# A change to a kernel

A Trainium2 kernel in raw Bass for eight cores. Each change is traced through the code before it is run; then its result is given, and at the end why.

## The inputs

From the reference program:

~~~python
kernel_name = 'mk_prb_d1_jaxref_1024_7d342d'
def setup_inputs(seed: int = 0):
    np.random.seed(seed)
    _w = jnp.asarray
    def _L0_attn_setup():
        import jax, jax.numpy as jnp
        import numpy as np
        _PAIRS = [(0, 1), (0, 2), (0, 3), (1, 2), (1, 3), (2, 3)]
        _J6 = jnp.array([[0, 0, 0, 0, 0, 1], [0, 0, 0, 0, -1, 0], [0, 0, 0, 1, 0, 0], [0, 0, 1, 0, 0, 0], [0, -1, 0, 0, 0, 0], [1, 0, 0, 0, 0, 0]], dtype=jnp.float32)
        _SCALE = 6.0 ** (-0.5)
        def exterior(p1, p2):
            parts = [p1[..., i] * p2[..., j] - p1[..., j] * p2[..., i] for i, j in _PAIRS]
            L = jnp.stack(parts, axis=-1)
            n = jnp.maximum(jnp.linalg.norm(L, axis=-1, keepdims=True), 1e-12)
            return L / n
        key = jax.random.key(seed)
        ks = jax.random.split(key, 9)
        B, T, D, H = (2, 2048, 1024, 16)
        s = D ** (-0.5)
        return {'x': jax.random.normal(ks[0], (B, T, D), dtype=jnp.float32), 'W1_q': jax.random.normal(ks[1], (4 * H, D), dtype=jnp.float32) * s, 'W2_q': jax.random.normal(ks[2], (4 * H, D), dtype=jnp.float32) * s, 'W1_k': jax.random.normal(ks[3], (4 * H, D), dtype=jnp.float32) * s, 'W2_k': jax.random.normal(ks[4], (4 * H, D), dtype=jnp.float32) * s, 'W_v': jax.random.normal(ks[5], (D, D), dtype=jnp.float32) * s, 'b_v': jnp.zeros((D,), dtype=jnp.float32), 'W_out': jax.random.normal(ks[6], (D, D), dtype=jnp.float32) * s, 'b_out': jnp.zeros((D,), dtype=jnp.float32)}
    _L0_attn_in = _L0_attn_setup()
    def _L0_ffn_setup():
        import jax, jax.numpy as jnp
        import numpy as np
        OUT_FEATURES = 512
        IN_FEATURES = 512
        def _unfold_tt(G1, G2):
            W = jnp.einsum('abcd,cefg->abefdg', G1, G2)
            return W.reshape(OUT_FEATURES, IN_FEATURES)
        key = jax.random.key(seed)
        ks = jax.random.split(key, 5)
        std = np.sqrt(2.0 / IN_FEATURES).astype(np.float32)
        x = jax.random.normal(ks[0], (8, 4096, 2 * IN_FEATURES), dtype=jnp.float32)
        G1_R = jax.random.uniform(ks[1], (1, 32, 4, 32), jnp.float32, -std, std)
        G2_R = jax.random.uniform(ks[2], (4, 16, 1, 16), jnp.float32, -std, std)
        G1_I = jax.random.uniform(ks[3], (1, 32, 4, 32), jnp.float32, -std, std)
        G2_I = jax.random.uniform(ks[4], (4, 16, 1, 16), jnp.float32, -std, std)
        bias_real = jnp.zeros((OUT_FEATURES,), jnp.float32)
        bias_imag = jnp.zeros((OUT_FEATURES,), jnp.float32)
        return {'x': x, 'G1_R': G1_R, 'G2_R': G2_R, 'G1_I': G1_I, 'G2_I': G2_I, 'bias_real': bias_real, 'bias_imag': bias_imag}
    _L0_ffn_in = _L0_ffn_setup()
    _d = {
        "L0_attn_x": _L0_attn_in["x"],
        "L0_attn_W1_q": _L0_attn_in["W1_q"],
        "L0_attn_W2_q": _L0_attn_in["W2_q"],
        "L0_attn_W1_k": _L0_attn_in["W1_k"],
        "L0_attn_W2_k": _L0_attn_in["W2_k"],
        "L0_attn_W_v": _L0_attn_in["W_v"],
        "L0_attn_b_v": _L0_attn_in["b_v"],
        "L0_attn_W_out": _L0_attn_in["W_out"],
        "L0_attn_b_out": _L0_attn_in["b_out"],
        "L0_ffn_G1_R": _L0_ffn_in["G1_R"],
        "L0_ffn_G2_R": _L0_ffn_in["G2_R"],
        "L0_ffn_G1_I": _L0_ffn_in["G1_I"],
        "L0_ffn_G2_I": _L0_ffn_in["G2_I"],
        "L0_ffn_bias_real": _L0_ffn_in["bias_real"],
        "L0_ffn_bias_imag": _L0_ffn_in["bias_imag"],
    }
    _x0 = _d["L0_attn_x"]
    _d["L0_attn_x"] = jax.random.normal(jax.random.fold_in(jax.random.key(seed), 1), (32, 2048, 1024), dtype=_x0.dtype)
    del _x0
    return _d
~~~

## The kernel

This version passes the check below. Lines that stand in the diff are not repeated here, as marked.

~~~python
import numpy as np
from collections import deque
from contextlib import ExitStack
import concourse.bass as bass
import concourse.mybir as mybir
from concourse.bass import AP
from concourse.bass_utils import run_bass_kernel_spmd
F32 = mybir.dt.float32
BF16 = mybir.dt.bfloat16
AF = mybir.ActivationFunctionType
OP = mybir.AluOpType
AX = mybir.AxisListType
NB = 4
T = 2048
D = 1024
H = 16
CH = 4
NCH = 4
RING = 20
SCALE = 6.0 ** (-0.5)
LN2 = 0.6931471805599453
COMP = [3, 2, 0, 1]
class Sem:
    def __init__(self, stack, nc, name):
        self.h = stack.enter_context(nc.semaphore(name))
        self.n = 0
        self.had = {}
    def inc(self, instr, k=1):
        instr.then_inc(self.h, k)
        self.n += k
        return self.n
    def wait(self, eng, n):
        if n > self.had.get(id(eng), 0):
            eng.wait_ge(self.h, n)
            self.had[id(eng)] = n
def view(t, off, dims, p0=0, np_=128):
    a = t[:]
    row = a.ap[0][0]
    return AP(a.tensor, a.offset + p0 * row + off, [[row, np_]] + [list(d) for d in dims])
def dview(a, off, dims):
    return AP(a.tensor, a.offset + off, [list(d) for d in dims])
def build(nb=NB):
    nc = bass.Bass("TRN2", target_bir_lowering=False, dynamic_dma_scratch_size=4096)
    def din(name, shape):
        return nc.dram_tensor(name, list(shape), F32, kind="ExternalInput").ap()
    x_d = din("x", [nb * T, D])
    wqk_d = din("wqkT", [D, 256])
    wv_d = din("wvT", [D, D])
    wo_d = din("woP", [D, D])
# ... lines 50 to 60 stand in the diff
        return st.enter_context(nc.sbuf_tensor(name, [128, cols], dtype))
    with st:
        wqk = sb("wqk", 8 * 256, BF16)
        wv = sb("wv", 8 * 1024, BF16)
        wo = sb("wo", 8 * 1024, BF16)
        wr = sb("wr", 4 * 512, BF16)
        wi = sb("wi", 4 * 512, BF16)
        wn = sb("wn", 4 * 512, BF16)
        xnT = [sb(f"xnT{i}", CH * 1024, BF16) for i in range(4)]
        vt = sb("vt", RING * 1024, BF16)
        fk = sb("fk", RING * 512, BF16)
        fq = [sb(f"fq{i}", 4 * 512, BF16) for i in range(2)]
        oT = [sb(f"oT{i}", 8 * 512, BF16) for i in range(2)]
        ex = [sb(f"ex{i}", 4 * 512, BF16) for i in range(3)]
        xst = [sb(f"xst{i}", D, F32) for i in range(3)]
        xb = [sb(f"xb{i}", D, F32) for i in range(2)]
        xnb = [sb(f"xnb{i}", D, BF16) for i in range(2)]
        fpad = sb("fpad", 2 * 1024, BF16)
        qks = sb("qks", 8 * 96, F32)
        ua = sb("ua", 4 * 96, F32)
        ub = sb("ub", 4 * 96, F32)
        n2 = sb("n2", 64, F32)
        rn = sb("rn", 64, F32)
# ... lines 84 to 94 stand in the diff
            return st.enter_context(nc.psum_tensor(name, [128, cols], F32))
        S = ps("S", 2048)
        OA = ps("OA", 512)
        OB = ps("OB", 512)
        DN = ps("DN", 512)
        F = ps("F", 512)
# ... lines 101 to 107 stand in the diff
        d_f = sem("f")
        d_xb = [sem(f"xb{i}") for i in range(2)]
        d_y = [sem(f"y{i}") for i in range(2)]
# ... lines 111 to 124 stand in the diff
        acc_free = [0, 0]
# ... lines 126 to 150 stand in the diff
                vS.wait(SY, x_used[s])
                d_x[s].inc(SY.dma_start(xst[s][:], x_d[t * 128:(t + 1) * 128, :]), 16)
        def ln_stats(t):
            s, q = t % 3, stat[t % 2]
            d_x[s].wait(VE, 16 * (t // 3 + 1))
# ... lines 156 to 212 stand in the diff
                return view(qks, v * 96 + slot * 16, [[192, 4], [16, 3], [1, 16]])
            def one3(v):
                return view(qks, v * 96, [[192, 4], [0, 3], [1, 16]])
            def first(t, half):
                return view(t, half * 48, [[96, 4], [1, 48]])
            def first3(t, half):
                return view(t, half * 48, [[96, 4], [16, 3], [1, 16]])
            def products():
                vS.wait(VE, f_tok)
                vS.inc(VE.tensor_tensor(first(ua, 0), plane(0, 2, 3), plane(1, 3, 3), OP.mult))
                vS.inc(VE.tensor_tensor(first(ub, 0), plane(0, 3, 3), plane(1, 2, 3), OP.mult))
                vS.inc(VE.tensor_tensor(first3(ua, 1), plane3(0, 1), one3(1), OP.mult))
                vS.inc(VE.tensor_tensor(first3(ub, 1), one3(0), plane3(1, 1), OP.mult))
            def squares():
                vS.wait(VE, vS.n)
                vS.inc(VE.tensor_tensor(ua[:], ua[:], ub[:], OP.subtract))
                vS.wait(VE, vS.n)
                vS.inc(VE.tensor_tensor(ub[:], ua[:], ua[:], OP.mult))
            got = []
            def norms():
                vS.wait(VE, vS.n)
                vS.inc(VE.tensor_reduce(view(n2, 0, [[16, 4], [1, 16]]),
# ... lines 235 to 248 stand in the diff
                    return view(ua, off, [[192, 2], [1, 16], [16, n]])
                def rnb(side, n):
                    return view(rn, side * 16, [[32, 2], [1, 16], [0, n]])
                vS.inc(VE.tensor_tensor(heads(0, 6), comps(0, 6), rnb(0, 6), OP.mult))
# ... lines 253 to 261 stand in the diff
                for j in range(2):
                    t = t0 + j
                    d_f.inc(SY.dma_start_transpose(
                        view(fq[c % 2], (t % CH) * 128, [[512, 4], [1, 128]]),
                        fpad[:, j * 1024:j * 1024 + 512]), 16)
# ... lines 267 to 281 stand in the diff
                                start=(kc == 0), stop=(kc == 7))
                if kc == 7:
                    tS.inc(ins)
                yield 1.0
            tS.wait(VE, tS.n)
# ... lines 287 to 295 stand in the diff
            if t < 2:
                vS.wait(SY, outb_in[0])
            d_xb[s].inc(SY.dma_start(xb[s][:], x_d[t * 128:(t + 1) * 128, :]), 16)
            d_xb[s].wait(GE, d_xb[s].n)
            vS.wait(GE, outb_in[0])
            for h in range(2):
# ... lines 302 to 311 stand in the diff
                          start=(kc == 0), stop=False)
                yield 1.0
            vS.wait(TE, o_in[c])
            d_wo.wait(TE, 64)
            for gs in range(8):
                o = gs * 512 + (t % CH) * 128
                ins = TE.matmul(F[:], oT[c % 2][:, o:o + 128],
                                wo[:, gs * 1024 + half * 512:gs * 1024 + half * 512 + 512],
                                start=False, stop=(gs == 7))
                if gs == 7:
                    tS.inc(ins)
                yield 1.0
            tS.wait(VE, tS.n)
# ... lines 325 to 379 stand in the diff
                                    start=(k == 0), stop=(k == 15))
                    if k == 15:
                        tS.inc(ins)
                    yield 1.0
                cols = slice(half * 512, half * 512 + 512)
                d_b.wait(VE, 32)
# ... lines 386 to 427 stand in the diff
                sS.wait(TE, acc_free[1])
            e = ex[i % 3]
            for part, acc in enumerate((OA, OB, DN)):
                for m in range(4):
                    o = (t % RING) * 1024 + (4 * g + m) * 64 + part * 32
                    ins = TE.matmul(acc[32 * m:32 * m + 32, off:512],
                                    ones[:, 0:32] if part == 2 else vt[:, o:o + 32],
# ... lines 435 to 571 stand in the diff
        for s in range(2):
            d_y[s].wait(SY, d_y[s].n)
    return nc
def kernel(L0_attn_x, L0_attn_W1_q, L0_attn_W2_q, L0_attn_W1_k, L0_attn_W2_k,
           L0_attn_W_v, L0_attn_b_v, L0_attn_W_out, L0_attn_b_out,
           L0_ffn_G1_R, L0_ffn_G2_R, L0_ffn_G1_I, L0_ffn_G2_I,
           L0_ffn_bias_real, L0_ffn_bias_imag):
    def f32(a):
        return np.asarray(a, dtype=np.float32)
    x = np.ascontiguousarray(f32(L0_attn_x))
    sides = [(f32(L0_attn_W1_q), f32(L0_attn_W2_q)), (f32(L0_attn_W1_k), f32(L0_attn_W2_k))]
    cols = [m.reshape(H, 4, D)[:, i, :] for side in sides for m in side for i in COMP]
    wqkT = np.ascontiguousarray(np.concatenate(cols, axis=0).T)
    wvT = np.ascontiguousarray(f32(L0_attn_W_v).T)
    feat = np.array([(4 * g + m) * 64 + s * 32 + d
                     for g in range(4) for s in range(2) for m in range(4) for d in range(32)])
    woP = np.ascontiguousarray(f32(L0_attn_W_out).T[feat])
# ... lines 589 to 603 stand in the diff
        m = dict(shared)
        m["x"] = np.ascontiguousarray(x[core * NB:(core + 1) * NB].reshape(NB * T, D))
        in_maps.append(m)
    res = run_bass_kernel_spmd(nc, in_maps, core_ids=list(range(8)))
    return np.concatenate([np.asarray(r["y"], dtype=np.float32).reshape(NB, T, D) for r in res.results], axis=0)
~~~

## The check

Each version is built for the chip and then run in the instruction-level simulator with its race detector on. The run must end, and the outputs must be finite and agree with the reference within bounds. A version can fail by a data race, a semaphore race, a deadlock, NaN or inf, wrong values, a read of memory that it has not written, or a refusal by the build. The simulator fills memory that was never written with NaN and refuses most reads of bytes that still belong to an earlier tile. The race detector takes semaphore waits and drains, with what follows from them, as order. Queue order serves between TensorE's matmuls and transposes, except in the row-tile case below; on another engine it does not order a compute instruction's write after an earlier compute instruction's read, whatever the distance. It also counts as data races, when nothing orders them, two engines on one PSUM bank and 32-partition quadrant, reads included; two matmuls from different row tiles of one tiling mode into one bank and quadrant; and two Pool instructions in which different Q7 cores both read or both write the same 16 partitions, the cores being counted from each operand's start partition. A wait on an engine's compute instruction covers its earlier compute instructions. Most reads of SBUF or PSUM bytes last written under another tensor's name are refused, padding included.

## Change 1, to the kernel above

~~~diff
--- before.py
+++ after.py
@@ -50,11 +50,9 @@
     bv_d = din("bvP", [128, 8])
     bout_d = din("bout", [D])
     bri_d = din("bri", [D])
-    g1_d = din("g1t", [2, 128, 32])
-    g2_d = din("g2c", [2, 4, 256])
-    del_d = din("c_delta", [128, 32])
-    tri_d = din("c_tri", [128, 128])
-    cv_d = din("c_vec", [128, 2])
+    g1_d = din("g1x", [2, 32, 128])
+    g2_d = din("g2x", [2, 16, 64])
+    tri_d = din("c_tri", [128, 256])
     y_d = nc.dram_tensor("y", [nb * T, D], F32, kind="ExternalOutput").ap()
     st = ExitStack()
     def sb(name, cols, dtype):
@@ -84,11 +82,9 @@
         stat = [sb(f"stat{i}", 16, F32) for i in range(2)]
         rden = sb("rden", 512, F32)
         outb = sb("outb", D, F32)
-        tri = sb("tri", 128, BF16)
+        tri = sb("tri", 256, BF16)
         ones = sb("ones", 32, BF16)
         cvec = sb("cvec", 2, F32)
-        delta = sb("delta", 32, F32)
-        g1s = sb("g1s", 64, F32)
         bvs = sb("bvs", 8, F32)
         bvh = sb("bvh", 16, BF16)
         def ps(name, cols):
@@ -101,7 +97,8 @@
         def sem(name):
             return Sem(st, nc, "sem_" + name)
         tS, vS, sS, gS = sem("t"), sem("v"), sem("s"), sem("g")
-        d_wqk, d_wv, d_wo, d_c = sem("wqk"), sem("wv"), sem("wo"), sem("c")
+        d_wqk, d_wo, d_c = sem("wqk"), sem("wo"), sem("c")
+        d_wv = [sem(f"wv{i}") for i in range(2)]
         d_tri, d_g2, d_b = sem("tri"), sem("g2"), sem("b")
         d_x = [sem(f"x{i}") for i in range(3)]
         d_xt = [sem(f"xt{i}") for i in range(2)]
@@ -111,14 +108,17 @@
         TE, VE, SE, GE, SY = nc.tensor, nc.vector, nc.scalar, nc.gpsimd, nc.sync
         NT = nb * T // 128
         NC = NT // CH
-        f_free = [("v", 0)]
+        f_free = [0]
         x_used = [0, 0, 0]
         xt_in = {}
+        xnb_free = [None, None]
         xt_used = {}
         f_in = {}
+        fpad_free = [None]
         v_in = {}
         o_in = {}
         o_used = {}
+        q_used = [0, 0]
         kv_used = {}
         s_free = [0, 0]
         ex_free = [0, 0, 0]
@@ -126,25 +126,28 @@
         xb_in = [0, 0]
         outb_in = [0]
         ffn_in = [0]
-        for i in range(3):
-            d_x[i].inc(SY.dma_start(xst[i][:], x_d[i * 128:(i + 1) * 128, :]), 16)
-        d_c.inc(SY.dma_start(cvec[:], cv_d), 16)
-        d_c.inc(SY.dma_start(delta[:], del_d), 16)
-        d_c.inc(SY.dma_start(bvs[:], bv_d), 16)
-        for ri in range(2):
-            d_c.inc(SY.dma_start(g1s[:, ri * 32:(ri + 1) * 32], g1_d[ri]), 16)
-        g2s = [xb[0][:, 0:256], xb[0][:, 256:512]]
+        def wait_for(eng, token):
+            if token is not None:
+                token[0].wait(eng, token[1])
+        ident = tri[:, 128:256]
+        d_tri.inc(GE.dma_start(tri[:], tri_d), 16)
         d_wqk.inc(GE.dma_start(view(wqk, 0, [[256, 8], [1, 256]]),
                                dview(wqk_d, 0, [[256, 128], [128 * 256, 8], [1, 256]])), 16)
-        d_tri.inc(GE.dma_start(tri[:], tri_d), 16)
-        for q in range(4):
-            d_wv.inc(GE.dma_start(view(wv, q * 2048, [[1024, 2], [1, 1024]]),
-                                  dview(wv_d, q * 256 * 1024, [[1024, 128], [128 * 1024, 2], [1, 1024]])), 16)
+        for half in range(2):
+            for q in range(2):
+                d_wv[half].inc(GE.dma_start(view(wv, q * 4096 + half * 512, [[1024, 4], [1, 512]]),
+                                            dview(wv_d, q * 512 * 1024 + half * 512,
+                                                  [[1024, 128], [128 * 1024, 4], [1, 512]])), 16)
         for q in range(4):
             d_wo.inc(GE.dma_start(view(wo, q * 2048, [[1024, 2], [1, 1024]]),
                                   dview(wo_d, q * 256 * 1024, [[1024, 128], [128 * 1024, 2], [1, 1024]])), 16)
+        for i in range(3):
+            d_x[i].inc(SY.dma_start(xst[i][:], x_d[i * 128:(i + 1) * 128, :]), 16)
+        vS.inc(VE.memset(cvec[:, 0:1], 1e-5))
+        vS.inc(VE.memset(cvec[:, 1:2], 20 * LN2))
         vS.inc(VE.memset(ones[:], 1.0))
         vS.inc(VE.memset(fpad[:], 0.0))
+        consts = vS.n
         def load_x(t):
             s = t % 3
             if t >= 3:
@@ -156,57 +159,90 @@
             vS.inc(VE.bn_stats(q[:, 0:6], xst[s][:, 0:512]))
             vS.inc(VE.bn_stats(q[:, 6:12], xst[s][:, 512:1024]))
             vS.wait(VE, vS.n)
-            vS.inc(VE.bn_aggr(q[:, 12:14], q[:, 0:12]))
-            vS.wait(SE, vS.n)
-            d_c.wait(SE, 80)
+            return vS.inc(VE.bn_aggr(q[:, 12:14], q[:, 0:12]))
+        def ln_rstd(t, stats):
+            q = stat[t % 2]
+            vS.wait(SE, max(stats, consts))
             sS.inc(SE.activation(q[:, 14:15], q[:, 13:14], AF.Ln, bias=cvec[:, 0:1]))
             sS.wait(SE, sS.n)
-            sS.inc(SE.activation(q[:, 15:16], q[:, 14:15], AF.Exp, scale=-0.5))
-            return sS.n
-        def ln_apply(t, rstd):
+            return sS.inc(SE.activation(q[:, 15:16], q[:, 14:15], AF.Exp, scale=-0.5))
+        def ln_apply(t, rstd, on_pe=False):
             s, q, u = t % 3, stat[t % 2], t % 2
             c = t // CH
             sS.wait(VE, rstd)
-            if t >= 2:
-                d_xt[u].wait(VE, 16 * (t // 2))
+            wait_for(VE, xnb_free[u])
             x_used[s] = vS.inc(VE.tensor_scalar(xnb[u][:], xst[s][:], q[:, 12:13], q[:, 15:16],
                                                 OP.subtract, OP.mult))
+            if on_pe:
+                transpose_x(t)
+                return
             vS.wait(SY, x_used[s])
             if c >= 4:
                 tS.wait(SY, xt_used[c - 4])
             dst = view(xnT[c % 4], (t % CH) * 1024, [[128, 8], [1, 128]])
-            xt_in[t] = (u, d_xt[u].inc(SY.dma_start_transpose(dst, xnb[u][:]), 16))
-        def ln_pieces(t):
+            xt_in[t] = xnb_free[u] = (d_xt[u], d_xt[u].inc(SY.dma_start_transpose(dst, xnb[u][:]), 16))
+        def ln_pieces(t, then):
             got = []
-            return [lambda: got.append(ln_stats(t)), lambda: ln_apply(t, got[0])]
-        def wait_f():
-            eng, n = f_free[0]
-            (vS if eng == "v" else sS).wait(TE, n)
+            def apply():
+                ln_apply(t, got[1])
+                then()
+            return [("v", lambda: got.append(ln_stats(t))),
+                    ("s", lambda: got.append(ln_rstd(t, got[0]))),
+                    ("v", apply)]
+        def transpose_pe(p, blocks):
+            sS.wait(TE, s_free[p])
+            d_tri.wait(TE, 16)
+            for k, blk in enumerate(blocks):
+                ins = TE.matmul(S[:, p * 1024 + k * 128:p * 1024 + (k + 1) * 128], blk, ident,
+                                start=True, stop=True)
+            return tS.inc(ins)
+        def transpose_x(t):
+            p, u = t % 2, t % 2
+            vS.wait(TE, x_used[t % 3])
+            mm = transpose_pe(p, [xnb[u][:, k * 128:(k + 1) * 128] for k in range(8)])
+            xnb_free[u] = (tS, mm)
+            tS.wait(SE, mm)
+            o = (t % CH) * 1024
+            s_free[p] = sS.inc(SE.activation(xnT[t // CH][:, o:o + 1024], S[:, p * 1024:(p + 1) * 1024],
+                                             AF.Copy))
+            xt_in[t] = (sS, sS.n)
+        def transpose_features(t0):
+            for j in range(2):
+                t, p = t0 + j, j
+                mm = transpose_pe(p, [fpad[:, j * 1024 + k * 128:j * 1024 + (k + 1) * 128] for k in range(8)])
+                tS.wait(SE, mm)
+                sS.inc(SE.activation(view(fq[0], t * 128, [[512, 4], [1, 128]]),
+                                     view(S, p * 1024, [[128, 4], [1, 128]]), AF.Copy))
+                s_free[p] = sS.inc(SE.activation(fk[:, t * 512:t * 512 + 512],
+                                                 S[:, p * 1024 + 512:(p + 1) * 1024], AF.Copy))
+            fpad_free[0] = (tS, mm)
+            f_in[t0 // 2] = (sS, sS.n)
         def xnT_of(t, kc):
             o = (t % CH) * 1024 + kc * 128
             return xnT[(t // CH) % 4][:, o:o + 128]
-        def qk_unit(c, p, bg):
+        def evicted(n):
+            f_free[0] = n
+            background()
+        def qk_unit(c, p, on_pe=False):
             t0 = c * CH + 2 * p
             d_wqk.wait(TE, 16)
-            wait_f()
+            vS.wait(TE, f_free[0])
             for j in range(2):
-                u, n = xt_in[t0 + j]
-                d_xt[u].wait(TE, n)
+                wait_for(TE, xt_in[t0 + j])
                 for kc in range(8):
                     ins = TE.matmul(F[:, j * 256:(j + 1) * 256], xnT_of(t0 + j, kc),
                                     wqk[:, kc * 256:(kc + 1) * 256], start=(kc == 0), stop=(kc == 7))
                     if (j, kc) == (1, 7):
                         tS.inc(ins)
                     yield 0.5
-            mm = tS.n
-            while bg:
-                bg.popleft()()
-            tS.wait(VE, mm)
+            while ext:
+                ext.popleft()[1]()
+            tS.wait(VE, tS.n)
             vS.inc(VE.tensor_copy(view(qks, 0, [[96, 8], [1, 64]]), view(F, 0, [[64, 8], [1, 64]])))
-            f_free[0] = ("v", vS.inc(VE.tensor_copy(view(qks, 64, [[96, 8], [1, 32]]),
-                                                    view(F, 16, [[64, 8], [1, 32]]))))
-            bg.extend(exterior_pieces(t0))
-        def exterior_pieces(t0):
+            n = vS.inc(VE.tensor_copy(view(qks, 64, [[96, 8], [1, 32]]), view(F, 16, [[64, 8], [1, 32]])))
+            ext.extend(exterior_pieces(t0, on_pe))
+            evicted(n)
+        def exterior_pieces(t0, on_pe=False):
             def plane(v, slot, n):
                 return view(qks, v * 96 + slot * 16, [[192, 4], [1, n * 16]])
             def plane3(v, slot):
@@ -235,14 +271,15 @@
                                         view(ub, 0, [[96, 4], [1, 16], [16, 6]]), AX.X, OP.add))
                 vS.wait(VE, vS.n)
                 vS.inc(VE.tensor_scalar(n2[:], n2[:], 1e-24, None, OP.max))
-                vS.wait(SE, vS.n)
-                d_c.wait(SE, 80)
+                got.append(vS.n)
+            def rsqrt():
+                vS.wait(SE, max(got[0], consts))
                 sS.inc(SE.activation(rn[:], n2[:], AF.Ln, scale=2.0 ** 40))
                 sS.wait(SE, sS.n)
                 got.append(sS.inc(SE.activation(rn[:], rn[:], AF.Exp, scale=-0.5, bias=cvec[:, 1:2])))
             def scale():
-                sS.wait(VE, got[0])
-                d_f.wait(VE, d_f.n)
+                sS.wait(VE, got[1])
+                wait_for(VE, fpad_free[0])
                 def heads(off, n):
                     return (view(fpad, off, [[1024, 2], [32, 16], [1, n]]))
                 def comps(off, n):
@@ -253,9 +290,12 @@
                 vS.inc(VE.tensor_tensor(heads(512, 3), comps(96 + 48, 3), rnb(1, 3), OP.mult))
                 vS.inc(VE.tensor_tensor(heads(515, 3), comps(96, 3), rnb(1, 3), OP.mult))
                 c = t0 // CH
+                if on_pe:
+                    vS.wait(TE, vS.n)
+                    transpose_features(t0)
+                    return
                 vS.wait(SY, vS.n)
-                if c >= 2:
-                    tS.wait(SY, o_used_before_q[c % 2])
+                tS.wait(SY, q_used[c % 2])
                 b = t0 // 16
                 if b >= 1:
                     tS.wait(SY, kv_used[b - 1] if t0 % 16 >= CH else kv_used.get(b - 2, 0))
@@ -267,15 +307,13 @@
                     d_f.inc(SY.dma_start_transpose(
                         view(fk, (t % RING) * 512, [[128, 4], [1, 128]]),
                         fpad[:, j * 1024 + 512:j * 1024 + 1024]), 16)
-                f_in[t0 // 2] = d_f.n
+                f_in[t0 // 2] = fpad_free[0] = (d_f, d_f.n)
             f_tok = vS.n
-            return [products, squares, norms, scale]
-        o_used_before_q = [0, 0]
+            return [("v", products), ("v", squares), ("v", norms), ("s", rsqrt), ("v", scale)]
         def v_unit(t, half):
-            u, n = xt_in[t]
-            d_xt[u].wait(TE, n)
-            d_wv.wait(TE, 64)
-            wait_f()
+            wait_for(TE, xt_in[t])
+            d_wv[half].wait(TE, 32)
+            vS.wait(TE, f_free[0])
             for kc in range(8):
                 ins = TE.matmul(F[:], xnT_of(t, kc),
                                 wv[:, kc * 1024 + half * 512:kc * 1024 + half * 512 + 512],
@@ -287,9 +325,11 @@
             b = t // 16
             if b >= 1:
                 tS.wait(VE, kv_used[b - 1] if t % 16 >= CH else kv_used.get(b - 2, 0))
+            if t == 2 * CH:
+                gS.wait(VE, ffn_in[0])
             o = (t % RING) * 1024 + half * 512
             v_in[t, half] = vS.inc(VE.tensor_copy(vt[:, o:o + 512], F[:]))
-            f_free[0] = ("v", v_in[t, half])
+            evicted(v_in[t, half])
         def load_xb(t):
             s = t % 2
             d_y[s].wait(SY, 16 * (t // 2))
@@ -302,10 +342,10 @@
                 gS.inc(GE.tensor_tensor(xb[s][:, h * 512:(h + 1) * 512], xb[s][:, h * 512:(h + 1) * 512],
                                         outb[:, h * 512:(h + 1) * 512], OP.add))
             xb_in[s] = gS.n
-        def out_unit(t, half, later):
+        def out_unit(t, half):
             c, s = t // CH, t % 2
-            vS.wait(TE, ffn_in[0])
-            wait_f()
+            gS.wait(TE, ffn_in[0])
+            vS.wait(TE, f_free[0])
             for kc in range(8):
                 w = (wr, wi)[half] if kc < 4 else (wn, wr)[half]
                 TE.matmul(F[:], xnT_of(t, kc), w[:, (kc % 4) * 512:(kc % 4) * 512 + 512],
@@ -325,55 +365,54 @@
             xt_used[c] = o_used[c] = tS.n
             gS.wait(VE, xb_in[s])
             cols = slice(half * 512, half * 512 + 512)
-            f_free[0] = ("v", vS.inc(VE.tensor_tensor(xb[s][:, cols], F[:], xb[s][:, cols], OP.add)))
+            n = vS.inc(VE.tensor_tensor(xb[s][:, cols], F[:], xb[s][:, cols], OP.add))
             if half == 1:
                 vS.wait(SY, vS.n)
                 d_y[s].inc(SY.dma_start(y_d[t * 128:(t + 1) * 128, :], xb[s][:]), 16)
                 if t + 2 < NT:
                     later.append(lambda: load_xb(t + 2))
-        def ffn_unit(ri, j):
-            eb = oT[1][:].bitcast(F32)
-            d_c.wait(VE, 80)
-            d_g2.wait(VE, 32)
-            tS.wait(VE, ffn_mm[0])
-            for h in range(2):
-                vS.inc(VE.tensor_tensor(
-                    dview(eb, h * 1024, [eb.ap[0], [128, 8], [16, 8], [1, 16]]),
-                    view(delta, j * 8, [[0, 8], [1, 8], [0, 16]]),
-                    view(xb[0], ri * 256 + h * 128, [[16, 8], [0, 8], [1, 16]]), OP.mult))
-            vS.wait(TE, vS.n)
-            wait_f()
-            for e in range(16):
-                ins = TE.matmul(F[:, e * 32:(e + 1) * 32], eb[:, e * 128:(e + 1) * 128],
-                                g1s[:, ri * 32:(ri + 1) * 32], start=True, stop=True)
-                if e == 15:
-                    ffn_mm[0] = tS.inc(ins)
-                yield 0.5
-            tS.wait(VE, tS.n)
-            src = view(F, 0, [[1, 32], [32, 16]])
-            dst = (wr, wi)[ri]
-            vS.inc(VE.tensor_copy(view(dst, j * 512, [[16, 32], [1, 16]]), src))
-            if ri == 1:
-                vS.inc(VE.tensor_scalar(view(wn, j * 512, [[16, 32], [1, 16]]), src, -1.0, None, OP.mult))
-            f_free[0] = ("v", vS.n)
-            ffn_in[0] = vS.n
-        ffn_mm = [0]
+            evicted(n)
+        def ffn_weights():
+            fb = vt[:].bitcast(F32)
+            g1o, g2o, to = 8 * 512, 8 * 512 + 1024, 8 * 512 + 1536
+            def fview(off, dims):
+                return dview(fb, off, [list(fb.ap[0])] + dims)
+            for ri in range(2):
+                for j in range(4):
+                    d_g2.inc(SY.dma_start(fview(g1o + (ri * 4 + j) * 128, [[1, 128]]),
+                                          dview(g1_d[ri], j * 8 * 128, [[128, 8], [0, 16], [1, 128]])), 16)
+                d_g2.inc(SY.dma_start(fview(g2o + ri * 64, [[1, 64]]),
+                                      dview(g2_d[ri], 0, [[0, 8], [64, 16], [1, 64]])), 16)
+            d_g2.wait(GE, d_g2.n)
+            for ri in range(2):
+                for j in range(4):
+                    for c in range(4):
+                        a = fview(g1o + (ri * 4 + j) * 128 + c * 32, [[1, 32], [0, 16]])
+                        b = fview(g2o + ri * 64 + c * 16, [[0, 32], [1, 16]])
+                        if c > 0:
+                            gS.inc(GE.tensor_tensor(fview(to + 512, [[16, 32], [1, 16]]), a, b, OP.mult))
+                            gS.wait(GE, gS.n)
+                            dst = fview(to, [[1, 512]]) if c < 3 else (wr, wi)[ri][:, j * 512:(j + 1) * 512]
+                            gS.inc(GE.tensor_tensor(dst, fview(to, [[1, 512]]), fview(to + 512, [[1, 512]]),
+                                                    OP.add))
+                        else:
+                            gS.inc(GE.tensor_tensor(fview(to, [[16, 32], [1, 16]]), a, b, OP.mult))
+                        gS.wait(GE, gS.n)
+            ffn_in[0] = gS.inc(GE.tensor_scalar(wn[:], wi[:], -1.0, None, OP.mult))
         def bias_unit():
-            d_c.wait(VE, 80)
+            d_c.wait(VE, 16)
             vS.inc(VE.tensor_copy(bvh[:, 0:8], bvs[:]))
             vS.wait(VE, vS.n)
             vS.inc(VE.tensor_tensor(bvh[:, 8:16], bvs[:], bvh[:, 0:8], OP.subtract))
             vS.wait(VE, vS.n)
             vS.inc(VE.tensor_copy(view(vt, 18 * 1024, [[128, 16], [1, 128]]), view(bvh, 0, [[1, 16], [0, 128]])))
             tok = vS.n
-            vS.wait(GE, ffn_in[0])
-            tS.wait(GE, ffn_mm[0])
             for s, src in enumerate((bout_d, bri_d)):
                 d_b.inc(GE.dma_start(xb[s][:], dview(src, 0, [[0, 128], [1, 1024]])), 16)
             d_wo.wait(TE, 64)
             vS.wait(TE, tok)
             for half in range(2):
-                wait_f()
+                vS.wait(TE, f_free[0])
                 for k in range(16):
                     ins = TE.matmul(F[:], vt[:, 18 * 1024 + k * 128:18 * 1024 + k * 128 + 128],
                                     wo[:, (k % 8) * 1024 + half * 512:(k % 8) * 1024 + half * 512 + 512],
@@ -386,42 +425,50 @@
                 vS.inc(VE.tensor_tensor(outb[:, cols], xb[0][:, cols], xb[1][:, cols], OP.add))
                 tS.wait(VE, tS.n)
                 vS.wait(VE, vS.n)
-                f_free[0] = ("v", vS.inc(VE.tensor_tensor(outb[:, cols], F[:], outb[:, cols], OP.add)))
+                evicted(vS.inc(VE.tensor_tensor(outb[:, cols], F[:], outb[:, cols], OP.add)))
             outb_in[0] = vS.n
             load_xb(0)
             load_xb(1)
-        def scores(i, c, g, kt, pair):
+        def shape(c, kt):
+            return max(kt - 4 * (c % NCH), 0) * 128
+        def scores(c, g, kt):
             b, w = c // NCH, c % NCH
             t = 16 * b + kt
-            off = max(kt - 4 * w, 0) * 128
-            sS.wait(TE, s_free[pair])
-            d_f.wait(TE, f_in[max(t // 2, (16 * b + 4 * w + 3) // 2)])
-            for j in range(2):
-                m = 2 * pair + j
+            off = shape(c, kt)
+            sS.wait(TE, max(s_free))
+            wait_for(TE, f_in[max(t // 2, (16 * b + 4 * w + 3) // 2)])
+            for m in range(4):
+                o = (t % RING) * 512 + g * 128
                 ins = TE.matmul(S[:, m * 512 + off:(m + 1) * 512],
-                                fk[32 * m:32 * m + 6, (t % RING) * 512 + g * 128:(t % RING) * 512 + g * 128 + 128],
+                                fk[32 * m:32 * m + 6, o:o + 128],
                                 fq[c % 2][32 * m:32 * m + 6, g * 512 + off:(g + 1) * 512],
                                 start=True, stop=True, tile_position=(32 * m, 0))
-            o_used_before_q[c % 2] = tS.inc(ins)
-            tS.wait(SE, tS.n)
+                if m % 2 == 1:
+                    tS.inc(ins)
+            q_used[c % 2] = tS.n
+        def exps(i, c, kt, mm, part):
+            off = shape(c, kt)
+            m, n = (2 * part, 2) if part is not None else (0, 4)
+            tS.wait(SE, mm)
             tS.wait(SE, ex_free[i % 3])
-            e = ex[i % 3]
-            dims = [[512, 2], [1, 512 - off]]
-            s_free[pair] = sS.inc(SE.activation(view(e, pair * 1024 + off, dims),
-                                                view(S, pair * 1024 + off, dims), AF.Exp, scale=SCALE))
-            tok = ("s", sS.n)
-            if pair == 1 and kt >= 4 * w:
-                sS.wait(VE, sS.n)
-                d_tri.wait(VE, 16)
-                blk = view(e, off, [[512, 4], [1, 128]])
-                tok = ("v", vS.inc(VE.tensor_tensor(blk, blk, view(tri, 0, [[0, 4], [1, 128]]), OP.mult)))
-            return tok
+            dims = [[512, n], [1, 512 - off]]
+            k = sS.inc(SE.activation(view(ex[i % 3], m * 512 + off, dims),
+                                     view(S, m * 512 + off, dims), AF.Exp, scale=SCALE))
+            if part in (0, None):
+                s_free[0] = k
+            if part in (1, None):
+                s_free[1] = k
+        def mask(i, c, g, kt, tok):
+            sS.wait(VE, tok[1])
+            d_tri.wait(VE, 16)
+            blk = view(ex[i % 3], shape(c, kt), [[512, 4], [1, 128]])
+            return (vS, vS.inc(VE.tensor_tensor(blk, blk, view(tri, 0, [[0, 4], [1, 128]]), OP.mult)))
         def sums(i, c, g, kt, tok):
             b, w = c // NCH, c % NCH
             t = 16 * b + kt
             last = 4 * w + 3
-            off = max(kt - 4 * w, 0) * 128
-            (sS if tok[0] == "s" else vS).wait(TE, tok[1])
+            off = shape(c, kt)
+            wait_for(TE, tok)
             vS.wait(TE, v_in[t, g // 2])
             if kt == 0:
                 vS.wait(TE, acc_free[0])
@@ -435,137 +482,146 @@
                                     e[:, m * 512 + off:(m + 1) * 512],
                                     start=(kt == 0), stop=(kt == last), tile_position=(0, 32 * m))
             ex_free[i % 3] = tS.inc(ins)
-            if kt == last:
-                normalize(c, g)
-        def normalize(c, g):
+            if kt == last and g == 3 and w == NCH - 1:
+                kv_used[b] = tS.n
+        def reciprocals():
             tS.wait(SE, tS.n)
             vS.wait(SE, acc_free[0])
             acc_free[1] = sS.inc(SE.activation(rden[:], DN[:], AF.Ln))
             sS.wait(SE, sS.n)
-            sS.inc(SE.activation(rden[:], rden[:], AF.Exp, scale=-1.0))
-            sS.wait(VE, sS.n)
+            return sS.inc(SE.activation(rden[:], rden[:], AF.Exp, scale=-1.0))
+        def normalize(c, g, mm, r):
+            tS.wait(VE, mm)
+            sS.wait(VE, r)
             tS.wait(VE, o_used.get(c - 2, 0))
-            if c == 1:
-                tS.wait(VE, ffn_mm[0])
             for part, acc in enumerate((OA, OB)):
                 o = (2 * g + part) * 512
                 vS.inc(VE.tensor_tensor(oT[c % 2][:, o:o + 512], acc[:], rden[:], OP.mult))
             acc_free[0] = vS.n
             if g == 3:
                 o_in[c] = vS.n
-                if c % NCH == NCH - 1:
-                    kv_used[c // NCH] = tS.n
-        for ri in range(2):
-            d_g2.inc(SY.dma_start(xb[0][:, ri * 256:(ri + 1) * 256],
-                                  dview(g2_d[ri], 0, [[256, 4], [0, 32], [1, 256]])), 16)
-        d_tri.wait(TE, 16)
-        vS.wait(TE, 2)
-        bg = deque()
+        ext = deque()
+        lns = deque()
         later = deque()
-        for t in range(CH):
-            for piece in ln_pieces(t):
+        def background():
+            lanes = [lane for lane in (ext, lns) if lane]
+            for lane in lanes:
+                kind, piece = lane.popleft()
                 piece()
-            load_x(t + 3)
+                if kind == "v":
+                    return
+        vS.wait(TE, consts)
+        d_c.inc(SY.dma_start(bvs[:], bv_d), 16)
+        def ln_group(tiles):
+            ready = {}
+            for k, t in enumerate(tiles):
+                ready[t] = ln_rstd(t, ln_stats(t))
+                if k > 0:
+                    ln_apply(tiles[k - 1], ready[tiles[k - 1]], True)
+                    load_x(tiles[k - 1] + 3)
+            ln_apply(tiles[-1], ready[tiles[-1]], True)
+            load_x(tiles[-1] + 3)
+        ln_group(range(CH))
         for p in range(2):
-            for _ in qk_unit(0, p, bg):
+            for _ in qk_unit(0, p, True):
                 pass
-            while bg:
-                bg.popleft()()
-        for t in range(CH):
-            for half in range(2):
+            while ext:
+                ext.popleft()[1]()
+        ffn_weights()
+        ln_group(range(CH, 2 * CH))
+        for half in range(2):
+            for t in range(CH):
                 for _ in v_unit(t, half):
                     pass
-            for piece in ln_pieces(CH + t):
-                piece()
-            if CH + t + 3 < NT:
-                load_x(CH + t + 3)
-        pend = None
+        def chunk_units(c):
+            nxt, prev = c + 1, c - 1
+            qk = [qk_unit(nxt, p) for p in range(2)] if nxt < NC else []
+            vs = [v_unit(nxt * CH + t, h) for t in range(CH) for h in range(2)] if nxt < NC else []
+            if c == 0:
+                outs = [bias_unit()]
+            else:
+                outs = [out_unit(prev * CH + t, h) for t in range(CH) for h in range(2)]
+            cost = 8.0 * len(qk) + 8.0 * len(vs) + (32.0 if c == 0 else 16.0 * len(outs))
+            units = deque()
+            if qk:
+                units.extend([qk[0], vs[0], vs[1]])
+            rest = deque(vs[2:])
+            for k, o in enumerate(outs):
+                units.append(o)
+                if rest:
+                    units.append(rest.popleft())
+                if k == 1 or len(outs) == 1:
+                    units.extend(qk[1:])
+            units.extend(rest)
+            return units, cost
+        pend = deque()
+        ends = deque()
         i = 0
+        BOUND = 14.0
+        def pull(units, state, target):
+            while units and state[0] < target:
+                try:
+                    state[0] += next(units[0])
+                except StopIteration:
+                    units.popleft()
+                    return
+        def finish_sums(p):
+            sums(*p)
+            _, c, g, kt, _ = p
+            if kt == 4 * (c % NCH) + 3:
+                mm = tS.n
+                ends.append((c, g, mm, reciprocals()))
         for c in range(NC):
             w = c % NCH
-            units = deque()
-            cost = 0.0
-            proj = deque()
-            outs = deque()
-            if c + 1 < NC:
-                for p in range(2):
-                    units.append(qk_unit(c + 1, p, bg))
-                cost += 16
-                for t in range(CH):
-                    for half in range(2):
-                        proj.append(v_unit((c + 1) * CH + t, half))
-                cost += 64
-            if c == 0:
-                for ri in range(2):
-                    for j in range(4):
-                        outs.append(ffn_unit(ri, j))
-                outs.append(bias_unit())
-                cost += 64 + 32
-            else:
-                for t in range(CH):
-                    for half in range(2):
-                        outs.append(out_unit((c - 1) * CH + t, half, later))
-                cost += 128
-            while proj or outs:
-                if proj:
-                    units.append(proj.popleft())
-                if outs:
-                    units.append(outs.popleft())
-            ln = deque()
+            units, cost = chunk_units(c)
             if c + 2 < NC:
-                for t in range(CH):
-                    tt = (c + 2) * CH + t
-                    a, z = ln_pieces(tt)
-                    ln.append(a)
-                    def apply(z=z, tt=tt):
-                        z()
-                        if tt + 3 < NT:
-                            later.append(lambda: load_x(tt + 3))
-                    ln.append(apply)
-            steps = [(g, kt) for g in range(4) for kt in range(4 * w + 4)]
-            state = {"done": 0.0, "n": 0}
-            def pull(target, one_unit=True):
-                while units and state["done"] < target:
-                    try:
-                        state["done"] += next(units[0])
-                    except StopIteration:
-                        units.popleft()
-                        if one_unit:
-                            return
-            total_bg = 8 + len(ln)
-            popped = 0
+                for t in range((c + 2) * CH, (c + 3) * CH):
+                    lns.extend(ln_pieces(t, lambda t=t: later.append(lambda: load_x(t + 3)) if t + 3 < NT else None))
+            nk = 4 * w + 4
+            steps = [(g, kt) for g in range(4) for kt in range(nk)]
+            per = (cost - 4 * BOUND) / (len(steps) - 4)
+            state, target = [0.0], 0.0
             for k, (g, kt) in enumerate(steps):
-                left = len(steps) - k
-                per = cost / len(steps)
-                bonus = 6.0 if (kt == 0 and g > 0) or kt == 0 else 0.0
-                tok = scores(i, c, g, kt, 0)
-                pull(per * (k + 0.5) + bonus)
-                tok = scores(i, c, g, kt, 1)
-                if pend is not None:
-                    sums(*pend)
-                pend = (i, c, g, kt, tok)
-                pull(per * (k + 1) + bonus)
-                while popped < total_bg * (k + 1) / len(steps):
-                    if bg:
-                        bg.popleft()()
-                    elif ln:
-                        ln.popleft()()
-                    popped += 1
+                quota = BOUND if kt == 1 else per
+                scores(c, g, kt)
+                mm = tS.n
+                whole = shape(c, kt) >= 256
+                exps(i, c, kt, mm if whole else mm - 1, None if whole else 0)
+                if pend and pend[-1][3] >= 4 * (pend[-1][1] % NCH):
+                    p = pend.pop()
+                    pend.append(p[:4] + (mask(*p),))
+                if quota > 9.0 and k >= 2:
+                    pull(units, state, target + 0.4 * quota)
+                if len(pend) == 2:
+                    finish_sums(pend.popleft())
+                if not whole:
+                    exps(i, c, kt, mm, 1)
+                pend.append((i, c, g, kt, (sS, sS.n)))
+                target += quota
+                if ends and c < NC - 1:
+                    pull(units, state, target - 0.3 * quota)
+                while ends:
+                    normalize(*ends.popleft())
+                pull(units, state, target)
                 if later and k % 2 == 1:
                     later.popleft()()
                 i += 1
             while units:
-                pull(1e9, False)
-            while bg:
-                bg.popleft()()
-            while ln:
-                ln.popleft()()
+                pull(units, state, 1e9)
+            for lane in (ext, lns):
+                while lane:
+                    lane.popleft()[1]()
             while later:
                 later.popleft()()
-        sums(*pend)
+        p = pend.pop()
+        pend.append(p[:4] + (mask(*p),))
+        while pend:
+            finish_sums(pend.popleft())
+        while ends:
+            normalize(*ends.popleft())
         for t in range(CH):
             for half in range(2):
-                for _ in out_unit((NC - 1) * CH + t, half, later):
+                for _ in out_unit((NC - 1) * CH + t, half):
                     pass
             while later:
                 later.popleft()()
@@ -589,15 +645,13 @@
     bvP = np.ascontiguousarray(f32(L0_attn_b_v)[feat].reshape(8, 128).T)
     bout = np.ascontiguousarray(f32(L0_attn_b_out))
     bri = np.concatenate([f32(L0_ffn_bias_real), f32(L0_ffn_bias_imag)])
-    g1t = np.stack([np.ascontiguousarray(f32(a)[0].transpose(1, 2, 0).reshape(128, 32))
+    g1x = np.stack([np.ascontiguousarray(f32(a)[0].transpose(2, 1, 0).reshape(32, 128))
                     for a in (L0_ffn_G1_R, L0_ffn_G1_I)])
-    g2c = np.stack([np.ascontiguousarray(f32(a)[:, :, 0, :].reshape(4, 256))
+    g2x = np.stack([np.ascontiguousarray(f32(a)[:, :, 0, :].transpose(2, 0, 1).reshape(16, 64))
                     for a in (L0_ffn_G2_R, L0_ffn_G2_I)])
-    c_delta = np.tile(np.eye(32, dtype=np.float32), (4, 1))
-    c_tri = (np.arange(128)[None, :] >= np.arange(128)[:, None]).astype(np.float32)
-    c_vec = np.tile(np.array([1e-5, 20 * LN2], dtype=np.float32), (128, 1))
-    shared = dict(wqkT=wqkT, wvT=wvT, woP=woP, bvP=bvP, bout=bout, bri=bri, g1t=g1t, g2c=g2c,
-                  c_delta=c_delta, c_tri=c_tri, c_vec=c_vec)
+    c_tri = np.concatenate([(np.arange(128)[None, :] >= np.arange(128)[:, None]).astype(np.float32),
+                            np.eye(128, dtype=np.float32)], axis=1)
+    shared = dict(wqkT=wqkT, wvT=wvT, woP=woP, bvP=bvP, bout=bout, bri=bri, g1x=g1x, g2x=g2x, c_tri=c_tri)
     nc = build(NB)
     in_maps = []
     for core in range(8):
~~~

### Trace

1. Hunks in order.
- Inputs: `g1x`, `g2x`, and a 256-wide `c_tri` (mask and identity). `delta`, `g1s`, `c_delta` and `c_vec` go.
- Semaphores: `d_wv` becomes two. `f_free` becomes a bare vS count.
- Prologue: DMA order changes, and `cvec` is memset.
- LayerNorm splits into stats, rstd and apply. The first eight tiles are transposed on TensorE through `S`.
- Chunk 0's features also go through `S` into `fq[0]` and `fk`.
- `qk_unit`, `v_unit` and `out_unit` call `evicted`, which pops background pieces.
- FFN weights are built on Pool in `vt` scratch.
- Scores, exp, mask and sums become a pipeline two steps deep. The driver loop is rewritten and the host packing changes.

2. Prologue constants. `cvec` and `ones` are written on VE. SE waits `max(stats, consts)` in `ln_rstd` and `max(got[0], consts)` in `rsqrt`, and TE runs `vS.wait(TE, consts)`. The removed `d_c.wait(SE, 80)` guarded a DMA that is gone. `d_c` now has one increment, met by `d_c.wait(VE, 16)`.

3. `wv`. With q=1 and half=1 the destination starts at 4096+512, four rows of 1024. The source starts at 512·1024+512. That is kc 4..7, columns 512..1023. Two DMAs per half give 32, which is what `d_wv[half].wait(TE, 32)` asks.

4. PE transpose. `matmul(S, blk, ident)` gives `blk.T @ I`, features by tokens. For p=1 it writes S columns 1024..2047, banks 2 and 3. Each matmul is 128 columns inside one bank and is its own group, so clearing the bank's bits loses nothing; the Trainium skill's PSUM page says the bits are cleared but not the data. Does TE overwrite a half that SE still reads? `sS.wait(TE, s_free[p])` closes that, and the other half lies in other banks. `xnb` reuse is held by `wait_for(VE, xnb_free[u])`, a tS token. The copy's column order `o + k*128 + token` matches `xnT_of`.

5. Features. `fpad` blocks 0..3 are q and 4..7 are k. They go to `fq[0]` with step 512 and to `fk` at t·512. `f_in[1]` is an sS count covering all earlier SE copies. The first DMA rewrite of `fq[0]` is for chunk 2 and waits `q_used[0]`, chunk 0's last scores. Those scores had waited the SE copies, so write-after-write is ordered too.

6. Stat buffers in `ln_group`. For t=2, `bn_stats` rewrites `stat[0]` after tile 0's `bn_aggr` read it. `ln_apply(0)` was issued at k=1 and waited sS, which itself waited that aggregate. SE's rewrite of column 15 waits stats(2), later on VE than apply(0). Ordered.

7. FFN values. `g1x` row d, column c·32+b; partition p of block j gets d = 8j + p//16. `g2x` row g = p%16, column c·16+e. The product goes to column b·16+e, summed over four c: the reference unfold, transposed. Scratch spans fp32 4096..6655, that is bf16 8192..13311, `vt` slots 8 to 12. Chunk 1's V uses slots 4 to 7. The first V write at t=8 has `gS.wait(VE, ffn_in[0])`, and half 0 of t=8 is the first such unit. Every dependent Pool pair has `gS.wait(GE, gS.n)`, and all operands start at partition 0. `d_g2` is awaited at its full 160. TE reads the weights after `gS.wait(TE, ffn_in[0])`.

8. Removed waits. `bias_unit` lost its GE waits on the FFN, which guarded G2 in `xb[0]`; `xb` no longer holds it. `normalize` lost the c==1 wait, which guarded `eb` in `oT[1]`; that is gone as well.

9. Can `ln_stats(11)` be emitted before `load_x(11)`? If `load_x(11)` came after `ln_apply(11)`, its `x_used[2]` would name that apply, and the queues would lock. At chunk end `lns` is flushed before `later`, so the trip must be run. Chunk 0: cost 16+64+32=112, per=56/12=4.67, targets 4.67, 18.67, 23.33, 28, 32.67, 46.67, ..., 88.67 (k=12), 102.67 (k=13). Evictions are qk0, v0, v1, bias twice, v2, qk1, v3..v7.
Pieces: qk0 products, v0 squares, v1 norms, bias rsqrt and stats8, bias scale, v2 rstd8, qk1 products, v3 squares, v4 norms, v5 rsqrt and apply8.
v5 ends at state 96. At k=13 the early pull to 94.27 leaves 95. The `ends` pull to 98.47 finishes v5 and appends `load_x(11)`. k is odd, so `later.popleft()()` emits it in that step. The flush reaches stats11 only after the chunk. Closed, though narrowly.

10. Middle and short chunks. With 18 evictions, apply of the first tile falls at the seventh and stats of the fourth at the eighteenth. In chunk 4 (per 12.67) the seventh comes at k=5. `later` then holds `load_xb` and the load, popped at k=5 and k=7, before k=15. `load_xb(t+2)` from out1 is emitted at k=5, before out4 (state 128 upward, about k=9 or later).

11. `kv_used[b-1]`. It is set when the previous chunk's last sums are popped, at step 1. In step 0 of a w=0 chunk the single pull ends at qk0, running only products. V units and `scale`, which index it, come later. `o_in[c]` is set by `normalize` in step 1, and out0 starts after qk0, v0 and v1.

12. Scores and exp. Row tiles write separate banks m. TE waits `max(s_free)`, the later half. With `mm - 1`, SE reads banks 0 and 1 after m=1's increment, while TE may write 2 and 3. `ex` ring: exps(i) waits `ex_free[i%3]`, set by sums(i-3), emitted in step i-1. The mask for i-1 is emitted in step i, and its vS token replaces the sS one before sums two steps later. The final mask follows the loop.

13. Normalization. `reciprocals` waits the sums and the previous `acc_free[0]`; the next group's kt=0 sums come a step later, after `normalize`, and wait both `acc_free` values. VE work pulled in between waits only on instructions already emitted. No cycle.

14. Exterior buffers. `qk_unit` empties `ext` before its copies. `products` waits `f_tok`, above the prior scale, so `ua` and `ub` are free. `scale` waits `fpad_free`, tS or d_f, whichever read last.

15. Weighing. No fault was found. The riskiest new access is the `xst` reload for tile 11 in chunk 0, closed by `if later and k % 2 == 1` at k=13; the `vt` scratch is closed by `gS.wait(VE, ffn_in[0])`. The lines in `load_xb` are unchanged. The forecast is a pass.

Verdict before the run: it passes the check (chance of passing: 83 in 100).

### Result

The version passed the check. It also gave the right result on a Trainium2 chip.

## Why change 1 passed

A near version failed with a semaphore race:

~~~text
SemaphoreRace: PE (I-520) waits for semaphore $105 sem_wv >= 32, which can be met by Pool (I-45) (incremented it to 16), Pool (I-46) (incremented it to 32) and also by Pool (I-47) (incremented it to 48), Pool (I-48) (incremented it to 64): on hardware the wait may pass after either.
~~~

From that version to this one:

~~~diff
--- before.py
+++ after.py
@@ -98,5 +98,6 @@
             return Sem(st, nc, "sem_" + name)
         tS, vS, sS, gS = sem("t"), sem("v"), sem("s"), sem("g")
-        d_wqk, d_wv, d_wo, d_c = sem("wqk"), sem("wv"), sem("wo"), sem("c")
+        d_wqk, d_wo, d_c = sem("wqk"), sem("wo"), sem("c")
+        d_wv = [sem(f"wv{i}") for i in range(2)]
         d_tri, d_g2, d_b = sem("tri"), sem("g2"), sem("b")
         d_x = [sem(f"x{i}") for i in range(3)]
@@ -135,7 +136,7 @@
         for half in range(2):
             for q in range(2):
-                d_wv.inc(GE.dma_start(view(wv, q * 4096 + half * 512, [[1024, 4], [1, 512]]),
-                                      dview(wv_d, q * 512 * 1024 + half * 512,
-                                            [[1024, 128], [128 * 1024, 4], [1, 512]])), 16)
+                d_wv[half].inc(GE.dma_start(view(wv, q * 4096 + half * 512, [[1024, 4], [1, 512]]),
+                                            dview(wv_d, q * 512 * 1024 + half * 512,
+                                                  [[1024, 128], [128 * 1024, 4], [1, 512]])), 16)
         for q in range(4):
             d_wo.inc(GE.dma_start(view(wo, q * 2048, [[1024, 2], [1, 1024]]),
@@ -312,5 +313,5 @@
         def v_unit(t, half):
             wait_for(TE, xt_in[t])
-            d_wv.wait(TE, 32 * half + 32)
+            d_wv[half].wait(TE, 32)
             vS.wait(TE, f_free[0])
             for kc in range(8):
~~~

The change splits the `wv` load by column half, so that `v_unit(t, 0)` can start before half 1 has landed. That is its weakest place: four Pool DMAs of `wv` may be in flight, and a half-0 wait may trust only two of them. The printed version holds through `d_wv = [sem(f"wv{i}") for i in range(2)]`. Each semaphore gets 2 × 16 = 32, and `d_wv[half].wait(TE, 32)` asks for that full total, so no other increment can meet it.

The near version put all four on one `d_wv` and waited `32 * half + 32`. Its message names Pool I-45 and I-46 (to 16 and 32) and I-47 and I-48 (to 48 and 64). By the printed issue order these are likely half 0's two loads and half 1's two. PE I-520 waits for 32 of a possible 64, which half 1's increments can help to fill while part of half 0 is still missing.

The rule is in the message and in the Trainium skill's DMA page: transfers finish independently, an intermediate count does not say which bytes landed, and transfers in flight together that are waited for separately need separate semaphores. The same page makes stale weights on a chip possible in the near version; that is not run. The old kernel was protected by `d_wv.wait(TE, 64)`, the total of all four loads.

The trace in hindsight. The forecast was right. Step 3 decided the place that the near version breaks: it counted two DMAs per half and matched 32 to `d_wv[half].wait(TE, 32)`. It did not state why a shared count would fail, and step 15 put the greatest risk elsewhere, on the reload for tile 11. One sentence of step 11 is false for chunk 15: that chunk has no `qk` or V units, so `out0` is its first unit and starts in step 0, before `normalize` sets `o_in[14]`. It is safe for another reason: per is (128 - 56)/60 = 1.2, so step 0 takes only two of the eight yields that come before `vS.wait(TE, o_in[c])`, and in step 1 `c < NC - 1` skips the pull ahead of `normalize`. Recounted: per = 56/12 = 4.67, v5 ending at 96 below 98.47, 160 on `d_g2`, scratch in slots 8 to 12, 18 evictions in chunk 4. Step 15 sets aside the lines in `load_xb`; the verdict did not turn on them. The result settles step 9's narrow load order and step 11's `kv_used` order for this schedule.

To carry over. When a load is split so that consumers may start on a part of it, check that each wait asks for the full total of a semaphore that only that part's DMAs increment, or that every increment it does not count is ordered after the wait or after the increments it counts. A partial threshold on a semaphore shared by concurrent DMAs does not say which of them landed.
